# A change to a kernel

A Trainium2 kernel in raw Bass. Each change is traced through the code before it is run; then its result is given, and at the end why.

## The kernel

This version passes the check below. Parts that the changes do not touch are left out, as marked.

~~~python
from contextlib import ExitStack
import concourse.bass as bass
from concourse import mybir
fp32 = mybir.dt.float32
bf16 = mybir.dt.bfloat16
u32 = mybir.dt.uint32
ALU = mybir.AluOpType
ACT = mybir.ActivationFunctionType
AX = mybir.AxisListType
P = 128
B, C = 16, 256
NG, GB = 4, 4
GT = GB * P
# ... lines 14 to 16 left out
T = 256
NE, EH = 8, 352
NH = -(-EH // P)
# ... lines 20 to 23 left out
EPS = 1e-5
STACK = 60
def width(i, n):
    return min(P, n - i * P)
class Chain:
    def __init__(self, eng, sem, start=0):
        self.eng, self.sem, self.start, self.n = eng, sem, start, 0
    def do(self, ins):
        ins.then_inc(self.sem, 1)
        self.n += 1
        return self.n
    def wait(self, n=None):
        self.eng.wait_ge(self.sem, self.start + (self.n if n is None else n))
def flamingo_kernel(nc, x, ctx, mask, g_xattn, g_ffn, time_decay, time_first, gate_wT, up_wT, down_wT,
                    gate_s, up_s, down_s, wqT, bq, wkT, bk, wvT, bv, Wg, W1, W3, W2, sw1, sw3, sw2, out):
    stack_scr = nc.dram_tensor("stack_scr", [B, 2, STACK * HEADS, T], bf16).ap()
    mask_scr = nc.dram_tensor("mask_scr", [9, B, T], bf16).ap()
# ... lines 41 to 46 left out
    with ExitStack() as keep:
        def sb(name, shape, dt=fp32, where=keep):
            return where.enter_context(nc.sbuf_tensor(name, shape, dt))
        def sem(name, where=keep):
            return where.enter_context(nc.semaphore(name))
        psum = keep.enter_context(nc.psum_tensor("psum", [P, 8 * 512], fp32))
        bank = [psum[:, i * 512:(i + 1) * 512] for i in range(8)]
        X = sb("X", [P, B, C])
        ident = sb("ident", [P, P])
        tg = sb("tg", [P, 4])
        neghalf = sb("neghalf", [P, GB])
        stats = sb("stats", [P, GB, 6])
        mv = sb("mv", [P, GB, 2])
        veps = sb("veps", [P, GB])
        rstd = sb("rstd", [P, GB])
        wsh1 = sb("wsh1", [P, 2, EH])
        wsh3 = sb("wsh3", [P, 2, EH])
        wsh2 = sb("wsh2", [P, NH, C])
        wgt = sb("wgt", [P, 2, 32])
        wq = sb("wq", [P, P])
        wk = sb("wk", [P, P])
        wv = sb("wv", [P, P])
        bqk = sb("bqk", [P, 2])
        bvb = sb("bvb", [P, P])
        maskT = sb("maskT", [P, 2, B])
        zeros = sb("zeros", [P, 2 * (C + 1)])
        space_w = sb("space_w", [P, 4 * INTER + NI * C])
        space_a = sb("space_a", [P, 4, 2 * GT])
        gw = space_w[:, 0:2 * INTER].rearrange("p (h i) -> p h i", h=2)
        uw = space_w[:, 2 * INTER:4 * INTER].rearrange("p (h i) -> p h i", h=2)
        dw = space_w[:, 4 * INTER:].rearrange("p (i c) -> p i c", c=C)
        Z4 = space_w[:, 0:B * ROW].rearrange("p (b c) -> p b c", c=ROW)
# ... lines 79 to 84 stand in the diff
        rstd4 = sb("rstd4", [P, B])
        m_ln = sem("m_ln")
        m_var = sem("m_var")
        m_rstd = sem("m_rstd")
        m_z4 = sem("m_z4")
        m_z4T = sem("m_z4T")
# ... lines 91 to 96 stand in the diff
            eng.sem_inc(s_alone[{nc.sync: "sp", nc.vector: "dve", nc.tensor: "pe", nc.gpsimd: "pool"}[eng]], 1)
        def layer_norm_stats(ch, src, n, stats=stats, mv=mv, veps=veps):
            for i in range(n):
                last = ch.do(ch.eng.bn_stats(stats[:, i, :], src(i)))
            ch.wait(last)
            alone(ch.eng)
            for i in range(n):
                last = ch.do(ch.eng.bn_aggr(mv[:, i, :], stats[:, i, :]))
            ch.wait()
            return ch.eng.tensor_scalar(veps[:, 0:n], mv[:, 0:n, 1], EPS, None, ALU.add)
        def layer_norm_steps(ch, src, dst, n, s_var, s_rstd, nth):
            layer_norm_stats(ch, src, n).then_inc(s_var, 1)
            ch.eng.wait_ge(s_rstd, nth)
            for i in range(n):
                last = ch.eng.tensor_scalar(dst(i), src(i), mv[:, i, 0:1], rstd[:, i:i + 1],
                                            ALU.subtract, ALU.mult)
                if i < n - 1:
                    ch.do(last)
            return last
        LN_STEPS = lambda n: n + n + n - 1
# ... lines 117 to 144 stand in the diff
                last = pe.transpose(to[:, b * P:(b + 1) * P], Z4[:, GB * g + b, h * P:(h + 1) * P], ident[:])
            last.then_inc(m_z4T, 1)
        def gu_shared(pe, g, i, side, first=False):
            m = width(i, EH)
            if not first and side == 0:
                pe.wait_ge(m_h, NH * (g - 1) + i + 1)
            for h in range(2):
                last = pe.matmul(bank[2 * i + side][0:m, :], (wsh1, wsh3)[side][:, h, i * P:i * P + m],
# ... lines 153 to 158 stand in the diff
        with ExitStack() as part:
            wkv = part.enter_context(ExitStack())
            def sbp(name, shape, dt=fp32):
                return sb(name, shape, dt, part)
            def sbw(name, shape, dt=fp32):
                return sb(name, shape, dt, wkv)
            def semp(name):
                return sem(name, part)
            at_one = []
            def primed(name):
                at_one.append(semp(name))
                return at_one[-1]
# ... lines 171 to 178 stand in the diff
            MB = sbp("MB", [P, NS, T])
            Z3 = sbp("Z3", [P, T])
            QK = sbp("QK", [P, 2 * T])
            PARTS = sbp("PARTS", [P, 6, T], bf16)
# ... lines 183 to 198 left out
            DEC = sbw("DEC", [P, 2, GT])
            mrow = sbw("mrow", [B, T])
            mfine = sbw("mfine", [P, B * T // P])
            mtmp = sbw("mtmp", [P, 3, B * T // P])
            mparts = sbw("mparts", [P, 3, 3, B * T // P], bf16)
            onesb = sbw("onesb", [B, T], bf16)
# ... lines 205 to 215 left out
            SA = sbw("SA", [P, 2, GT])
            SB = sbw("SB", [P, 2, GT])
            NUM = sbw("NUM", [P, 2, GT])
            DEN = sbw("DEN", [P, 2, GT])
            Y = sbw("Y", [P, 2, GT])
# ... lines 221 to 280 left out
            DB = [bank[6], bank[7]]
            after_wkv = []
            after_ln3 = []
            def later(count):
                return not isinstance(count, int) or count > 0
            def pe_wkv_in(pe, g, h, WB=WB):
                n = 2 * g + h
                before = 2 if n == 2 else 2 * n
# ... lines 289 to 292 left out
                if later(n - 1):
                    pe.wait_ge(s_exp, before)
# ... lines 295 to 299 left out
                if later(n - 1):
                    pe.wait_ge(s_pab, before)
# ... lines 302 to 305 left out
            def pe_keys_values(pe, u):
                j, side = divmod(u, 2)
                if u == 0:
                    pe.wait_ge(s_wkv, 32)
                if side == 0 and j % 2 == 0:
# ... lines 311 to 313 left out
                if side == 0:
# ... lines 315 to 322 left out
            def act_keys_values(act, u):
                j, side = divmod(u, 2)
                act.wait_ge(s_pr, u + 1)
                if side == 0:
                    act.activation(KR[:, 2 * j:2 * j + 2, :].rearrange("p b t -> p (b t)"), KV[0][:, :], ACT.Identity,
                                   bias=bqk[:, 1:2]).then_inc(s_keep, 1)
                else:
                    act.activation(VR[:, 2 * j:2 * j + 2, :, :].rearrange("p b s c -> p (b s c)"), KV[1][:, :],
# ... lines 331 to 346 left out
            def dve_scans(dve, g, h):
                n = 2 * g + h
                flat = lambda t: t[:, h, :, :].rearrange("p b t -> p (b t)")
                dve.tensor_tensor_scan(out=SB[:, h, :], data0=DEC[:, h, :], data1=flat(EA), initial=0.0,
                                       op0=ALU.mult, op1=ALU.add).then_inc(s_scan, 1)
                dve.wait_ge(s_pab, 2 * n + 1)
                dve.tensor_tensor_scan(out=SA[:, h, :], data0=DEC[:, h, :], data1=flat(PA), initial=0.0,
                                       op0=ALU.mult, op1=ALU.add).then_inc(s_scan, 1)
            def pool_sums(pool, g, h):
# ... lines 356 to 360 left out
                pool.tensor_tensor(DEN[:, h, :], SB[:, h, :], flat(EB), ALU.add).then_inc(s_den, 1)
                pool.wait_ge(s_scan, 2 * n + 2)
                pool.tensor_tensor(NUM[:, h, :], SA[:, h, :], flat(PB), ALU.add).then_inc(s_num, 1)
# ... lines 364 to 381 left out
            def dve_x1(dve, g, WB=WB):
                for k in range(2):
                    dve.wait_ge(s_yT, 2 * g + k + 1)
                    xs = X[:, bass.ds(GB * g + 2 * k, 2), :].rearrange("p b c -> p (b c)")
                    dve.scalar_tensor_tensor(out=xs, in0=WB[k][:, :], scalar=tg[:, 0:1], in1=xs,
                                             op0=ALU.mult, op1=ALU.add).then_inc(s_x1, 1)
# ... lines 388 to 404 left out
            def pool_rstd1(pool, g):
                pool.wait_ge(s_var1, 2 * g + 2)
                pool.tensor_tensor(rstd1[:, :], veps1[:, :], neghalf[:, 0:GB], ALU.pow).then_inc(s_rstd1, 1)
# ... lines 408 to 410 left out
            def act_z1(act, g):
                act.wait_ge(s_shift1, g)
                act.wait_ge(s_kT, 2 * g)
                for i in range(GB):
                    last = act.activation(Z1[:, i, :], xt_tile(g)(i), ACT.Identity, bias=shift1[:, i:i + 1],
                                          scale=rstd1[:, i:i + 1])
# ... lines 417 to 436 left out
            def pe_gu(pe, g, i, sides=(0, 1)):
                for side in sides:
# ... lines 439 to 442 left out
                    to, w = bank[2 * (i % 2) + side], (gw, uw)[side]
# ... lines 444 to 450 left out
                    last.then_inc((s_gate, s_gu)[side], 1)
            def columns(i):
                return slice(0, HALF_T if i == NI - 1 else GT)
            def act_tanh(act, g, i):
                n = columns(i)
                act.wait_ge(s_gate, NI * g + i + 1)
                act.activation(TH[:, i % 2, n], bank[2 * (i % 2)][:, n], ACT.Tanh, scale=hgs[:, i:i + 1]).then_inc(s_th, 1)
# ... lines 458 to 471 left out
            def pe_down(pe, g, j, DB, between=None):
# ... lines 473 to 475 left out
                to = [DB[f][:, j * C:(j + 1) * C] for f in range(2)]
# ... lines 477 to 489 left out
            def dve_x2(dve, g, DB, ks=(0, 1)):
                for k in ks:
                    dve.wait_ge(s_dn, 1 + 2 * g + k + 1)
                    xs = X[:, bass.ds(GB * g + 2 * k, 2), :].rearrange("p b c -> p (b c)")
                    dve.scalar_tensor_tensor(out=xs, in0=DB[k][:, :], scalar=tg[:, 2:3], in1=xs,
                                             op0=ALU.mult, op1=ALU.add).then_inc(s_x2, 1)
# ... lines 496 to 499 left out
            def pe_proj_q(pe, g, k, to=bank[7]):
                pe.wait_ge(a_z3, GB * g + k + 1)
                pe.matmul(to[:, 0:T], wq[:], Z3[:], start=True, stop=True).then_inc(a_proj, 1)
            def dve_z3(dve, b):
                dve.wait_ge(a_rstd, b // GB + 1 if isinstance(b, int) else NG)
# ... lines 505 to 510 left out
            def act_qk(act, b, of=bank[7]):
# ... lines 512 to 514 left out
                act.activation(QK[:, 0:T], of[:, 0:T], ACT.Identity, bias=bqk[:, 0:1]).then_inc(a_qk, 1)
# ... lines 516 to 529 left out
            def pool_query(pool, g, k):
                b = GB * g + k
                pool.wait_ge(a_qk, b + 1)
                pool.tensor_tensor(QK[:, 0:T], QK[:, 0:T], MB[:, k, :], ALU.mult).then_inc(a_masked, 1)
# ... lines 534 to 540 left out
            def sp_mask(sp, g, k):
                sp.dma_start(MB[:, k, :], mask[bass.ds(GB * g + k, 1), :].broadcast_to([P, T])).then_inc(a_cx[k], 16)
            def sp_store(sp, g, k):
# ... lines 544 to 546 left out
                to = stack_scr[bass.ds(b, 1), :, 0:6 * P, :].rearrange("o q (r c) t -> (o c) q r t", c=P)
                for side, block, parts in ((0, 0, (0, 3)), (1, 0, (3, 6)), (0, 3, (0, 2)), (1, 3, (4, 6)),
                                           (0, 5, (0, 1)), (1, 5, (5, 6))):
                    lo, hi = parts
# ... lines 551 to 563 left out
            def dve_one_of_last(dve, ch, i):
# ... lines 565 to 572 left out
                dve.tensor_scalar(veps3[:, GB * G3:B], mv3[:, GB * G3:B, 1], EPS, None, ALU.add).then_inc(a_var, 1)
            def pool_power3(pool, g):
                pool.wait_ge(a_var, g + 1)
                pool.tensor_tensor(rstd3[:, GB * g:GB * (g + 1)], veps3[:, GB * g:GB * (g + 1)], neghalf[:, 0:GB],
                                   ALU.pow).then_inc(a_rstd, 1)
# ... lines 578 to 580 left out
            with nc.Block() as block:
                @block.sync
                def _(sp):
# ... lines 584 to 596 left out
                    sp.dma_start(mfine[:], mask.rearrange("b (c t) -> (b c) t", t=B * T // P)).then_inc(s_mask, 16)
# ... lines 598 to 651 left out
                def _(act):
# ... lines 653 to 660 left out
                    act.activation(tg[:], gates[:], ACT.Tanh).then_inc(s_act0, 1)
                    act.activation(tdx[:], td[:], ACT.Exp).then_inc(s_act0, 1)
                    act.wait_ge(s_act0, 2)
                    act.activation(decay[:], tdx[:], ACT.Exp, scale=-1.0).then_inc(s_act0, 1)
# ... lines 665 to 696 left out
                def _(pool):
                    pool.memset(neghalf[:], -0.5).then_inc(s_pool0, 1)
# ... lines 699 to 791 left out
                def _(dve):
# ... lines 793 to 832 left out
                    before = ch.n
# ... lines 834 to 870 left out
            with ExitStack() as att:
                def sbp(name, shape, dt=fp32):
                    return sb(name, shape, dt, att)
                def semp(name):
                    return sem(name, att)
# ... lines 876 to 903 left out
                a_x3 = semp("a_x3")
                a_mg = semp("a_mg")
                SBK = [bank[0], bank[1]]
                THIRDS = [n % 3 for n in range(HEADS - 1)] + [1]
# ... lines 908 to 913 left out
                def rows_of(h):
                    lo = 64 * (h // HALF)
# ... lines 916 to 926 left out
                def score_T(pe, k, q, st, m):
                    rows, h = rows_of(turned_head(q, m))
                    to = TBK3[THIRDS[turned_at(q, st, m // 2)]]
# ... lines 930 to 945 left out
                def pe_scores(pe, g, k, p, SBK):
# ... lines 947 to 950 left out
                    for tt in range(2):
                        for n in (2 * p, 2 * p + 1):
                            last = score(pe, k, n, tt, SBK[(HEADS * (GB * g + k) + n) % 3])
# ... lines 954 to 962 left out
                def pe_both(pe, to_score, to_turn, p):
                    i, st = p // 2, p % 2
                    for n, half in ((2 * p, 1), (2 * p + 1, 0)):
                        to = SBK3[THIRDS[n]]
                        if first(GB * to_turn[0] + to_turn[1]) and p == 0:
                            pe.wait_ge(s_x2, 1 + 2 * G3 + n + 1)
                        score_bank(pe, *to_score, n)
                        score(pe, to_score[1], n, 0, to)
                        turned_bank(pe, *to_turn, i, st, half)
                        score_T(pe, to_turn[1], i, st, 2 * half)
                        score(pe, to_score[1], n, 1, to).then_inc(a_s, 1)
# ... lines 974 to 978 left out
                def pe_pv(pe, g, k, i, st):
# ... lines 980 to 985 left out
                    for m in range(4):
                        j = column_of(i, m)
                        last = pe.matmul(PVB[32 * j:32 * j + 32, (m // 2) * T:(m // 2 + 1) * T],
# ... lines 989 to 1003 left out
                def pool_z3(pool, pch, b):
                    pool.wait_ge(a_rstd, b // GB + 1 if isinstance(b, int) else NG)
                    pool.wait_ge(a_proj, b)
                    pch.do(pool.tensor_tensor(Z3[:], xb(b), mv3[:, bass.ds(b, 1), 0].broadcast_to([P, T]), ALU.subtract))
                    pch.wait()
                    pool.tensor_tensor(Z3[:], Z3[:], rstd3[:, bass.ds(b, 1)].broadcast_to([P, T]), ALU.mult).then_inc(a_z3, 1)
                def dve_reduce(dve, g, k, n, SBK=None):
# ... lines 1011 to 1014 left out
                    src = SBK[(HEADS * b + n) % 3] if SBK else SBK3[THIRDS[n]]
# ... lines 1016 to 1030 left out
                def dve_x3(dve, b):
                    dve.wait_ge(a_yo, b + 1)
                    dve.tensor_tensor(xb(b), xb(b), MISC[:, 0:T], ALU.add).then_inc(a_x3, 1)
                def act_nm(act, b):
# ... lines 1035 to 1037 left out
                    act.activation(NM[:], MISC[0:2 * HEADS, 0:P], ACT.Copy, scale=-1.0).then_inc(a_nm, 1)
# ... lines 1039 to 1053 left out
                def pool_vp(pool, pch, g, k):
# ... lines 1055 to 1057 left out
                    pch.do(pool.tensor_tensor(VF[:, :, :], VR[:, bass.ds(b, 1), :, :].rearrange("p b s c -> p (b s) c"),
                                              bvb[:, :].unsqueeze(1).broadcast_to([P, 2, P]), ALU.add))
# ... lines 1060 to 1067 left out
                def pool_np(pool, pch, b):
# ... lines 1069 to 1072 left out
                    for r in range(2):
                        if r > 0:
                            pch.wait()
                        pch.do(pool.tensor_tensor(NP[:, r, :], NM[:], nil, ALU.add))
# ... lines 1077 to 1082 left out
                def sp_fill(sp, g, k):
                    b = GB * g + k
                    sp.wait_ge(a_scr, 16 * N_STORE * (b + 1))
                    alone(sp)
                    if later(b - 3):
                        sp.wait_ge(a_s, HEADS * (b - 1) + 1)
                        alone(sp)
# ... lines 1090 to 1093 left out
                def sp_max_store(sp, g, k):
                    b = GB * g + k
                    sp.wait_ge(a_np, b + 1)
                    alone(sp)
                    sp.dma_start(max_scr[k % 2].rearrange("r p c -> p r c"), NP[:, :, :]).then_inc(a_mscr, 16)
                def sp_max_fill(sp, g, k):
                    sp.wait_ge(a_mscr, 16 * (GB * g + k + 1))
                    alone(sp)
                    for half in range(2):
                        lo = 64 * half + STACK - 3
                        sp.dma_start(QKA[lo:lo + 3, k, 0, :, :],
                                     max_scr[k % 2, :, HEADS * half:HEADS * (half + 1), :].rearrange("r (h t) c -> r h (t c)", t=2))\
                          .then_inc(a_mx[k], 16)
                def tail(b, p):
                    return 8 * (b - (B - 2)) + p if isinstance(b, int) and b >= B - 2 else None
                def first(b):
                    return isinstance(b, int) and b == 0
                def there(b, ahead=0):
                    return not isinstance(b, int) or 0 <= b + ahead < B
                FIRST_B = 3
                def turns(eng, slot, ch, sem_, per_batch):
# ... lines 1115 to 1118 left out
                    group = lambda g: Chain(eng, sem_, after + per_batch * GB * g) if ch else None
                    with eng.Fori(0, NG - 2) as g:
# ... lines 1121 to 1125 left out
                    for b in range(FIRST_B + GB * (NG - 2), B):
                        for p in range(8):
                            slot(ch_g, *divmod(b, GB), p)
                    for p in range(8):
# ... lines 1130 to 1136 stand in the diff
                    @block.sync
                    def _(sp):
                        for b in range(AHEAD_V):
# ... lines 1140 to 1142 left out
                            if b == 0:
                                sp.wait_ge(a_masked, 1)
                                alone(sp)
# ... lines 1146 to 1149 left out
                        def sp_batch(g, k):
# ... lines 1151 to 1155 left out
                            if there(b, 5):
                                sp.wait_ge(a_masked, b + 2)
                                alone(sp)
# ... lines 1159 to 1168 left out
                        for b in range(GB * (NG - 2) + 3, B):
                            sp_batch(*divmod(b, GB))
                    @block.scalar
                    def _(act):
# ... lines 1173 to 1186 left out
                        act_qk(act, AHEAD_Q)
                        act.wait_ge(s_dn, 1 + 2 * NG)
                        def slot(_, g, k, p):
# ... lines 1190 to 1195 stand in the diff
                                act_nm(act, b + 1)
                            if p == 7 and there(b, AHEAD_Z):
                                act_qk(act, b + AHEAD_Z)
# ... lines 1199 to 1202 left out
                    def _(pool):
                        pch = Chain(pool, a_pool)
# ... lines 1205 to 1221 left out
                        pool_rest(pool, AHEAD_V, 1)
                        pool_vp(pool, pch, 0, 2)
# ... lines 1224 to 1230 stand in the diff
                                pool_np(pool, pch, b + 1)
                            if p == 3 and isinstance(b, int) and b == 2:
# ... lines 1233 to 1241 left out
                    def _(pe):
# ... lines 1243 to 1254 left out
                        for i in range(1, NI):
                            for side in range(2):
                                pe_gu(pe, G3, i, (side,))
# ... lines 1258 to 1267 left out
                        def slot(_, g, k, p):
# ... lines 1269 to 1280 left out
                            if p == 0 and there(b, 1):
                                if there(b, AHEAD_Q):
                                    pe.wait_ge(a_qk, b + AHEAD_Q + 1)
                                else:
                                    pe.wait_ge(a_x3, b - 1)
                                pe_mxT(pe, *at(g, k, 1))
                            if p == 6 and there(b, AHEAD_Z):
                                if first(b):
                                    pe.wait_ge(a_nm, 2)
                                else:
                                    pe.wait_ge(a_x3, b)
                                pe_proj_q(pe, *at(g, k, AHEAD_Z))
                            if p == 3 and there(b, -1):
                                if there(b, 1):
                                    pe.wait_ge(a_nm, b + 2)
                                else:
                                    pe.wait_ge(a_x3, b - 1)
# ... lines 1298 to 1300 left out
                            if isinstance(b, int) and (b, p) in SHARED:
                                if (b, p) == (B - 1, 7):
                                    pe.wait_ge(m_zt, 2 * G3)
# ... lines 1304 to 1310 stand in the diff
                        fch = Chain(dve, s_dvech, after_wkv[0])
                        ln4 = Chain(dve, m_ln)
                        ch = Chain(dve, a_dve)
                        ln3 = Chain(dve, s_ln3, after_ln3[0])
                        def reduces(b, lo, hi):
                            for h in range(lo, hi):
# ... lines 1317 to 1333 left out
                        def slot(ch, g, k, p):
# ... lines 1335 to 1339 left out
                            if isinstance(b, int) and 8 * b + p in LAST_STATS:
# ... lines 1341 to 1343 left out
                            if p == 4 and there(b, -1):
                                dve_y(dve, ch, b - 1)
# ... lines 1346 to 1354 stand in the diff
        with ExitStack() as part:
            def sbp(name, shape, dt=fp32):
                return sb(name, shape, dt, part)
            def semp(name):
                return sem(name, part)
# ... lines 1360 to 1363 left out
            LT = sbp("LT", [P, GT])
# ... lines 1365 to 1376 left out
            nth = sbp("nth", [P, B])
# ... lines 1378 to 1387 left out
            POS = sbp("POS", [P, NE, B])
            pos = sbp("pos", [P, B])
# ... lines 1390 to 1398 stand in the diff
            XD = sbp("XD", [P, 2, 2, ROW])
            to_u = sbp("to_u", [P, NE, 2], u32)
            to_g = sbp("to_g", [P, NE, 2])
            XT = sbp("XT", [P, 2, 2, CAP])
# ... lines 1403 to 1409 stand in the diff
            m_lx = semp("m_lx")
            m_ex = semp("m_ex")
            m_oh = semp("m_oh")
            m_cum = semp("m_cum")
# ... lines 1414 to 1420 stand in the diff
            e_xd = [semp(f"e_xd{s}") for s in range(2)]
            e_xT = semp("e_xT")
            e_xt = semp("e_xt")
            e_gu = semp("e_gu")
            e_th = semp("e_th")
            e_h = semp("e_h")
# ... lines 1427 to 1432 left out
            with nc.Block() as block:
                @block.sync
                def _(sp):
# ... lines 1436 to 1441 left out
                    def load_w2(e, s):
                        sp.dma_start(WE2[:, s, 0:2, :], W2[bass.ds(e, 1), 0:2 * P, :]
                                     .rearrange("e (i p) c -> p (e i) c", p=P)).then_inc(e_w[s], 16)
                        sp.dma_start(WE2[0:EH - 2 * P, s, 2, :], W2[bass.ds(e, 1), 2 * P:EH, :]
# ... lines 1446 to 1458 left out
                    with sp.Fori(0, NE // 2 - 1) as e2:
                        for s in range(2):
                            e = 2 * e2 + s
                            sp.wait_ge(e_xT, e + 1)
                            alone(sp)
                            sp.wait_ge(m_id, 2 * (e + 1))
                            alone(sp)
                            load_tokens(e + 2, s)
                            sp.wait_ge(e_gu, NH * e + NH)
                            alone(sp)
                            load_w13(e + 2, s)
                            sp.wait_ge(e_dn, 1 + 2 * (e + 1))
                            alone(sp)
                            load_w2(e + 2, s)
                    for s in range(2):
                        sp.wait_ge(e_sc[s], 2 * 16 * (NE // 2))
# ... lines 1475 to 1480 stand in the diff
                    pool.memset(carry[:, :, 1:B], 1.0).then_inc(m_pool, 1)
                    pool.iota(rev[:], pattern=[[0, B], [-1, NE]], base=NE, channel_multiplier=0).then_inc(m_pool, 1)
                    pool.iota(tok[:], pattern=[[P, B]], base=0, channel_multiplier=1).then_inc(m_pool, 1)
                    pool.wait_ge(m_pool, 6)
                    pool.tensor_copy(revf[:], rev[:]).then_inc(m_pool, 1)
# ... lines 1486 to 1492 stand in the diff
                                                in_=Z4[:, t, :], in_offset=None).then_inc(m_scat, 16)
                    pool.wait_ge(m_stored, 16 * NG)
                    for e in range(NE):
                        s = e % 2
                        for a in range(2):
                            pool.wait_ge(e_oe, 1 + 2 * e + a + 1)
                            alone(pool)
                            pool.indirect_dma_start(out=out_rows, out_offset=bass.IndirectOffsetOnAxis(ap=to_u[:, e, a:a + 1], axis=0),
# ... lines 1501 to 1524 stand in the diff
                    def tanh_expert(e, i, first=False):
                        m = width(i, EH)
                        act.wait_ge(e_gu, NH * e + i + 1)
                        if not first:
                            act.wait_ge(e_h, NH * (e - 1) + i + 1)
                        act.activation(TH[0:m, i, 0:CAP], bank[i][0:m, 0:CAP], ACT.Tanh, scale=0.5).then_inc(e_th, 1)
                    def result(e):
# ... lines 1532 to 1535 left out
                        for a in range(2):
                            act.wait_ge(e_dn, 1 + 2 * e + a + 1)
                            act.activation(OE[:, s, a, :], bank[6 + a][:, 0:C], ACT.Copy,
                                           scale=to_g[:, e, a:a + 1]).then_inc(e_oe, 1)
                    act.wait_ge(m_h, NH * NG)
                    turn_tokens(0, 0)
                    for i in range(NH):
                        tanh_expert(0, i, first=True)
# ... lines 1544 to 1553 left out
                def _(pe):
                    def down_shared(g):
                        pe.wait_ge(m_xs, 1 + 2 * g)
                        for k in range(2):
                            for b in range(2):
                                t = 2 * k + b
                                for i in range(NH):
                                    if t == 0 and i in (0, NH - 1):
                                        pe.wait_ge(m_h, NH * g + (NH - 1 if i == 0 else NH))
                                    m = width(i, EH)
                                    last = pe.matmul(bank[6 + k][:, b * C:(b + 1) * C], HS[0:m, g % 2, i, t * P:(t + 1) * P],
# ... lines 1565 to 1602 stand in the diff
                        if not isinstance(e, int) or e > 0:
                            pe.wait_ge(e_xt, e)
                        for h in range(2):
# ... lines 1606 to 1609 left out
                    def gu_expert(e2, s, i, first=False):
                        e = 2 * e2 + s
                        m = width(i, EH)
# ... lines 1613 to 1615 left out
                        if not first:
                            pe.wait_ge(e_h, NH * (e - 1) + i + 1)
                        for w, lo in ((WE1, 0), (WE3, CAP)):
                            for h in range(2):
                                last = pe.matmul(bank[i][0:m, lo:lo + CAP], w[:, s, h, i * P:i * P + m],
                                                 XT[:, s, h, :], start=(h == 0), stop=(h == 1))
                        last.then_inc(e_gu, 1)
                    def down_expert(e, s):
                        pe.wait_ge(e_oe, 1 + 2 * e)
                        for a in range(2):
                            for i in range(NH):
                                if a == 0 and i in (0, NH - 1):
                                    pe.wait_ge(e_h, NH * e + (NH - 1 if i == 0 else NH))
                                m = width(i, EH)
# ... lines 1630 to 1636 stand in the diff
                    pe.wait_ge(m_xs, 1 + 2 * NG)
                    def step(e2, s, last=False):
                        e = 2 * e2 + s
# ... lines 1640 to 1647 left out
                        for s in range(2):
                            step(e2, s)
                    step(NE // 2 - 1, 0, last=True)
# ... lines 1651 to 1671 stand in the diff
                    dve.wait_ge(m_lb, 1)
                    ch.do(dve.tensor_copy(L[:, :, :].rearrange("p (g b) e -> p b g e", g=NG),
# ... lines 1674 to 1689 left out
                    ch.do(dve.tensor_reduce(sml[:], LX[:], axis=AX.X, op=ALU.add))
# ... lines 1691 to 1695 left out
                    ch.do(dve.tensor_tensor_scan(out=flat2(INC), data0=flat2(carry), data1=flat2(TOT), initial=0.0,
                                                 op0=ALU.mult, op1=ALU.add))
# ... lines 1698 to 1700 left out
                    ch.do(dve.tensor_tensor(flat2(POS), flat2(POS), bank[6][:, 0:NE * B], ALU.add))
                    ch.wait()
                    dve.sem_inc(m_pos, 1)
                    hidden_shared(ch, 1, 0)
                    ch.do(dve.tensor_tensor(key[:], OH[:], POS[:].rearrange("p e b -> p b e"), ALU.mult))
                    ch.wait()
                    ch.do(dve.tensor_reduce(pos[:], key[:], axis=AX.X, op=ALU.add))
# ... lines 1708 to 1712 left out
                    ch.do(dve.tensor_scalar(room[:], cnt[:], -1.0, float(CAP), ALU.mult, ALU.add))
                    ch.do(dve.tensor_reduce(nth[:], over[:, :, :].rearrange("p e b -> p b e"), axis=AX.X, op=ALU.add))
                    ch.wait()
                    ch.do(dve.tensor_tensor_scan(out=upto[:], data0=carry[:, 0, 1:1 + NE], data1=room[:], initial=0.0,
                                                 op0=ALU.mult, op1=ALU.add))
# ... lines 1718 to 1721 left out
                    ch.do(dve.tensor_tensor(key[:], by_e(upto), over_e(nth), ALU.is_le))
# ... lines 1723 to 1725 left out
                    ch.do(dve.tensor_reduce(spill[:], key[:], axis=AX.X, op=ALU.add))
                    ch.wait()
                    ch.do(dve.tensor_tensor(spill[:], spill[:], nth[:], ALU.add))
                    ch.do(dve.tensor_scalar(flat[:], kmax[:], -float(CAP), float(SLOTS), ALU.mult, ALU.add))
                    ch.wait()
                    ch.do(dve.tensor_tensor(flat[:], flat[:], pos[:], ALU.add))
# ... lines 1732 to 1736 left out
                    ch.do(dve.tensor_tensor(flat[:], flat[:], spill[:], ALU.add))
# ... lines 1738 to 1742 left out
                    def add_shared(g):
                        for k in range(2):
                            dve.wait_ge(m_dn, 1 + 2 * g + k + 1)
                            xs = X[:, bass.ds(GB * g + 2 * k, 2), :].rearrange("p b c -> p (b c)")
                            dve.scalar_tensor_tensor(out=xs, in0=bank[6 + k], scalar=tg[:, 3:4], in1=xs,
                                                     op0=ALU.mult, op1=ALU.add).then_inc(m_xs, 1)
# ... lines 1749 to 1758 stand in the diff
                        m = width(i, EH)
                        dve.wait_ge(e_th, NH * e + i + 1)
                        ch.do(dve.scalar_tensor_tensor(out=H1[0:m, i, 0:CAP], in0=TH[0:m, i, 0:CAP], scalar=1.0,
                                                       in1=bank[i][0:m, 0:CAP], op0=ALU.add, op1=ALU.mult))
# ... lines 1763 to 1765 left out
                        dve.scalar_tensor_tensor(out=HE[0:m, i, :], in0=H1[0:m, i, 0:CAP], scalar=0.5,
                                                 in1=bank[i][0:m, CAP:2 * CAP], op0=ALU.mult, op1=ALU.mult).then_inc(e_h, 1)
                    ch = Chain(dve, m_dve, before)
                    for e in range(NE):
# ... lines 1770 to 1773 left out
                        for i in range(NH):
                            hidden_expert(ch, e, i)
def kernel(**inputs):
# ... lines 1777 to 1781 left out
    column = lambda v: v.reshape(-1, P).T
    by_dim = _np.arange(P).reshape(HEADS, HD).T.reshape(-1)
    laid = {
        "x": a["x"], "ctx": a["ctx_2048"], "mask": a["mask_Bx1x2048_fk1"].reshape(B, T),
        "g_xattn": a["g_xattn"], "g_ffn": a["g_ffn"],
        "time_decay": column(a["L0_xattn_time_decay"]), "time_first": column(a["L0_xattn_time_first"]),
        "gate_wT": a["L0_ffn_gate_w"].T, "up_wT": a["L0_ffn_up_w"].T, "down_wT": a["L0_ffn_down_w"].T,
        "gate_s": a["L0_ffn_gate_s"], "up_s": a["L0_ffn_up_s"], "down_s": a["L0_ffn_down_s"],
        "wqT": a["L1_xattn_Wq"][by_dim].T, "bq": column(a["L1_xattn_bq"][by_dim]),
        "wkT": a["L1_xattn_Wk"][by_dim].T, "bk": column(a["L1_xattn_bk"][by_dim]),
        "wvT": a["L1_xattn_Wv"].T, "bv": a["L1_xattn_bv"],
# ... lines 1793 to 1804 left out
~~~

## The check

Each version is built for the chip and then run in the instruction-level simulator with its race detector on. The run must end, and the outputs must be finite and agree with the reference within bounds. A version can fail by a data race, a semaphore race, a deadlock, NaN or inf, wrong values, a read of memory that it has not written, or a refusal by the build. The simulator fills memory that was never written with NaN and refuses most reads of bytes that still belong to an earlier tile.

## Change 1, to the kernel above

~~~diff
--- before.py
+++ after.py
@@ -79,6 +79,12 @@
         Z2 = space_a[:, 0, :].rearrange("p (b c) -> p b c", b=GB)
         ZT, TH, H1 = (space_a[:, i, :].rearrange("p (h t) -> p h t", h=2) for i in (1, 2, 3))
         ZT4 = space_a[:, :, :].rearrange("p a t -> p (a t)").rearrange("p (h t) -> p h t", h=2)
+        KR = sb("KR", [P, B, T])
+        VR = sb("VR", [P, B, 2, P])
+        SH = KR[:, :, :].rearrange("p b t -> p (b t)")
+        THS = SH[:, 0:NH * GT].rearrange("p (i t) -> p i t", i=NH)
+        H1S = SH[:, NH * GT:2 * NH * GT].rearrange("p (i t) -> p i t", i=NH)
+        HS = VR[:, :, :, :].rearrange("p b s c -> p (b s c)")[:, 0:2 * NH * GT].rearrange("p (f i t) -> p f i t", f=2, i=NH)
         stats4 = sb("stats4", [P, B, 6])
         mv4 = sb("mv4", [P, B, 2])
         veps4 = sb("veps4", [P, B])
@@ -91,6 +97,8 @@
         m_zt = sem("m_zt")
         m_gu = sem("m_gu")
         m_h = sem("m_h")
+        m_th = sem("m_th")
+        m_dve = sem("m_dve")
         s_late = sem("s_late")
         s_alone = {e: sem(f"s_alone_{e}") for e in ("sp", "dve", "pe", "pool")}
         def alone(eng):
@@ -117,28 +125,31 @@
         def power_step(eng, n, s_var, s_rstd, nth):
             eng.wait_ge(s_var, nth)
             eng.tensor_tensor(rstd[:, 0:n], veps[:, 0:n], neghalf[:, 0:n], ALU.pow).then_inc(s_rstd, 1)
-        def dve_statistics(ch, g):
-            tiles = range(GB * g, GB * (g + 1))
+        LAST = range(B - 1, B)
+        OTHERS = range(GB * (NG - 1), B - 1)
+        def tiles_of(g):
+            return range(GB * g, GB * (g + 1))
+        def dve_statistics(ch, tiles):
+            lo, hi = tiles[0], tiles[-1] + 1
             for t in tiles:
                 ch.do(ch.eng.bn_stats(stats4[:, t, :], X[:, t, :]))
             ch.wait()
             for t in tiles:
                 ch.do(ch.eng.bn_aggr(mv4[:, t, :], stats4[:, t, :]))
             ch.wait()
-            ch.eng.tensor_scalar(veps4[:, GB * g:GB * (g + 1)], mv4[:, GB * g:GB * (g + 1), 1], EPS, None, ALU.add)\
-                .then_inc(m_var, 1)
-        def dve_normalise(dve, g):
-            dve.wait_ge(m_rstd, g + 1)
-            for t in range(GB * g, GB * (g + 1)):
+            ch.eng.tensor_scalar(veps4[:, lo:hi], mv4[:, lo:hi, 1], EPS, None, ALU.add).then_inc(m_var, 1)
+        def dve_normalise(dve, tiles, nth):
+            dve.wait_ge(m_rstd, nth)
+            for t in tiles:
                 last = dve.tensor_scalar(Z4[:, t, 0:C], X[:, t, :], mv4[:, t, 0:1], rstd4[:, t:t + 1],
                                          ALU.subtract, ALU.mult)
             last.then_inc(m_z4, 1)
-        def pool_power4(pool, g):
-            pool.wait_ge(m_var, g + 1)
-            pool.tensor_tensor(rstd4[:, GB * g:GB * (g + 1)], veps4[:, GB * g:GB * (g + 1)], neghalf[:, :],
-                               ALU.pow).then_inc(m_rstd, 1)
-        def pe_turn4(pe, g, h, to):
-            pe.wait_ge(m_z4, g + 1)
+        def pool_power4(pool, tiles, nth):
+            lo, hi = tiles[0], tiles[-1] + 1
+            pool.wait_ge(m_var, nth)
+            pool.tensor_tensor(rstd4[:, lo:hi], veps4[:, lo:hi], neghalf[:, 0:hi - lo], ALU.pow).then_inc(m_rstd, 1)
+        def pe_turn4(pe, g, h, to, nth):
+            pe.wait_ge(m_z4, nth)
             if g > 0:
                 pe.wait_ge(m_zt, 2 * g + h - 1)
             for b in range(GB):
@@ -153,6 +164,20 @@
                                  ZT4[:, h, bass.ds(GT * g, GT)], start=(h == 0), stop=(h == 1))
             if side == 1:
                 last.then_inc(m_gu, 1)
+        def tanh_shared(act, g, i, first=False):
+            m = width(i, EH)
+            act.wait_ge(m_gu, NH * g + i + 1)
+            if not first:
+                act.wait_ge(m_h, NH * (g - 1) + i + 1)
+            act.activation(THS[0:m, i, :], bank[2 * i][0:m, :], ACT.Tanh, scale=0.5).then_inc(m_th, 1)
+        def hidden_shared(ch, g, i):
+            m = width(i, EH)
+            ch.eng.wait_ge(m_th, NH * g + i + 1)
+            ch.do(ch.eng.scalar_tensor_tensor(out=H1S[0:m, i, :], in0=THS[0:m, i, :], scalar=1.0,
+                                              in1=bank[2 * i][0:m, :], op0=ALU.add, op1=ALU.mult))
+            ch.wait()
+            ch.eng.scalar_tensor_tensor(out=HS[0:m, g % 2, i, :], in0=H1S[0:m, i, :], scalar=0.5,
+                                        in1=bank[2 * i + 1][0:m, :], op0=ALU.mult, op1=ALU.mult).then_inc(m_h, 1)
         def dve_turn4(dve, g, h, to):
             dve.wait_ge(m_z4T, 2 * g + h + 1)
             dve.tensor_copy(ZT4[:, h, GT * g:GT * (g + 1)], to).then_inc(m_zt, 1)
@@ -171,8 +196,6 @@
             hgs = sbp("hgs", [P, NI])
             hgu = sbp("hgu", [P, NI])
             HP = sbp("HP", [P, 8, GT])
-            KR = sbp("KR", [P, B, T])
-            VR = sbp("VR", [P, B, 2, P])
             NS = GB
             G3 = NG - 1
             HALF = HEADS // 2
@@ -1130,7 +1153,7 @@
                         slot(ch_g, NG, 0, p)
                 PRO = [bank[4], bank[5], bank[6]]
                 DB = [bank[0], bank[1]]
-                LN4, TURN4 = 3, 9
+                LN4, TURN4, MOST4 = 3, 9, 16
                 SHARED = {(B - 1, 7): [(0, 0)], (B, 0): [(0, 1)], (B, 1): [(1, 0), (1, 1)], (B, 4): [(2, 0)]}
                 LAST_STATS = [2, 4, 10, 12, 18]
                 with nc.Block() as block:
@@ -1190,6 +1213,8 @@
                             b = GB * g + k
                             if p == 1 and there(b, -1):
                                 act_av(act, b - 1)
+                            if isinstance(b, int) and b == B and p in (2, 5):
+                                tanh_shared(act, 0, p // 3, first=True)
                             if there(b):
                                 act_exp(act, g, k, p // 2, p % 2)
                             if p == 0 and there(b, 1):
@@ -1224,7 +1249,9 @@
                         def slot(pch, g, k, p):
                             b = GB * g + k
                             if tail(b, p) in range(LN4, LN4 + G3):
-                                pool_power4(pool, tail(b, p) - LN4)
+                                pool_power4(pool, tiles_of(tail(b, p) - LN4), tail(b, p) - LN4 + 1)
+                            if tail(b, p) == MOST4:
+                                pool_power4(pool, OTHERS, NG)
                             if p == 0 and there(b, AHEAD_Q):
                                 pool_masked(pool, *at(g, k, AHEAD_Q))
                             if p == 1 and there(b, 1):
@@ -1304,7 +1331,7 @@
                                 for piece, side in SHARED[(b, p)]:
                                     gu_shared(pe, 0, piece, side, first=True)
                             if tail(b, p) in range(TURN4, TURN4 + 2 * G3):
-                                pe_turn4(pe, *divmod(tail(b, p) - TURN4, 2), SBK[(tail(b, p) - TURN4) % 2])
+                                pe_turn4(pe, *divmod(tail(b, p) - TURN4, 2), SBK[(tail(b, p) - TURN4) % 2], (tail(b, p) - TURN4) // 2 + 1)
                         turns(pe, slot, None, None, 0)
                     @block.vector
                     def _(dve):
@@ -1346,9 +1373,21 @@
                             if p == 5 and there(b, -1):
                                 dve_x3(dve, b - 1)
                             if tail(b, p) in range(LN4, LN4 + G3):
-                                dve_statistics(ln4, tail(b, p) - LN4)
+                                dve_statistics(ln4, tiles_of(tail(b, p) - LN4))
                             if tail(b, p) in range(LN4 + 1, LN4 + 1 + G3):
-                                dve_normalise(dve, tail(b, p) - LN4 - 1)
+                                dve_normalise(dve, tiles_of(tail(b, p) - LN4 - 1), tail(b, p) - LN4)
+                            if tail(b, p) == MOST4:
+                                dve.wait_ge(a_x3, B - 1)
+                                alone(dve)
+                                dve_statistics(ln4, OTHERS)
+                            if tail(b, p) == MOST4 + 1:
+                                dve_normalise(dve, OTHERS, NG)
+                            if tail(b, p) == MOST4 + 2:
+                                hidden_shared(Chain(dve, m_dve), 0, 0)
+                            if tail(b, p) == MOST4 + 5:
+                                dve.wait_ge(a_x3, B)
+                                alone(dve)
+                                dve_statistics(ln4, LAST)
                             if tail(b, p) in range(TURN4, TURN4 + 2 * G3):
                                 dve_turn4(dve, *divmod(tail(b, p) - TURN4, 2), SBK[(tail(b, p) - TURN4) % 2])
                         turns(dve, slot, ch, a_dve, 1)
@@ -1390,9 +1429,7 @@
             keepm = sbp("keepm", [P, B])
             flat = sbp("flat", [P, B])
             flat_u = sbp("flat_u", [P, B], u32)
-            TH = sbp("THs", [P, NH, GT])
-            H1 = sbp("H1s", [P, NH, GT])
-            HS = sbp("HS", [P, 2, NH, GT])
+            TH, H1 = THS, H1S
             WE1 = sbp("WE1", [P, 2, 2, EH])
             WE3 = sbp("WE3", [P, 2, 2, EH])
             WE2 = sbp("WE2", [P, 2, NH, C])
@@ -1403,7 +1440,6 @@
             HE = sbp("HE", [P, NH, CAP])
             OE = sbp("OE", [P, 2, 2, C])
             m_pool = semp("m_pool")
-            m_dve = semp("m_dve")
             m_lg = semp("m_lg")
             m_lt = semp("m_lt")
             m_lb = semp("m_lb")
@@ -1414,7 +1450,6 @@
             m_pos = semp("m_pos")
             m_flat = semp("m_flat")
             m_scat = semp("m_scat")
-            m_th = semp("m_th")
             m_dn = primed("m_dn")
             m_xs = primed("m_xs")
             e_w = [semp(f"e_w{s}") for s in range(2)]
@@ -1475,6 +1510,7 @@
                     sp.wait_ge(m_stored, 16 * NG)
                 @block.gpsimd
                 def _(pool):
+                    pool_power4(pool, LAST, NG + 1)
                     pool.memset(ones[:], 1.0).then_inc(m_pool, 1)
                     pool.memset(tri[:], 1.0).then_inc(m_pool, 1)
                     pool.memset(carry[:, :, 0:1], 0.0).then_inc(m_pool, 1)
@@ -1486,7 +1522,6 @@
                     pool.tensor_copy(Z4[:, :, C], tok[:]).then_inc(m_pool, 1)
                     pool.affine_select(out=tri[:], in_=tri[:], compare_op=ALU.is_gt, fill=0.0, base=0,
                                        pattern=[[1, P]], channel_multiplier=-1).then_inc(m_pool, 1)
-                    pool_power4(pool, NG - 1)
                     pool.wait_ge(m_flat, 2)
                     for t in range(B):
                         pool.indirect_dma_start(out=dispatched, out_offset=bass.IndirectOffsetOnAxis(ap=flat_u[:, t:t + 1], axis=0),
@@ -1501,24 +1536,17 @@
                                                     in_=OE[:, s, a, :], in_offset=None, compute_op=ALU.add).then_inc(e_sc[s], 16)
                 @block.scalar
                 def _(act):
-                    def tanh_shared(g, i, first=False):
-                        m = width(i, EH)
-                        act.wait_ge(m_gu, NH * g + i + 1)
-                        if not first:
-                            act.wait_ge(m_h, NH * (g - 1) + i + 1)
-                        act.activation(TH[0:m, i, :], bank[2 * i][0:m, :], ACT.Tanh, scale=0.5).then_inc(m_th, 1)
-                    for i in range(NH):
-                        tanh_shared(0, i, first=True)
-                    tanh_shared(1, 0)
+                    tanh_shared(act, 0, 2, first=True)
                     act.wait_ge(m_lg, 1)
                     act.activation(LT[:], bank[6], ACT.Copy).then_inc(m_lt, 1)
+                    tanh_shared(act, 1, 0)
                     act.wait_ge(m_lx, 1)
                     act.activation(flat2(LX), flat2(LX), ACT.Exp).then_inc(m_ex, 1)
-                    tanh_shared(1, 1)
-                    tanh_shared(1, 2)
+                    tanh_shared(act, 1, 1)
+                    tanh_shared(act, 1, 2)
                     with act.Fori(2, NG) as g:
                         for i in range(NH):
-                            tanh_shared(g, i)
+                            tanh_shared(act, g, i)
                     def turn_tokens(e, s):
                         act.wait_ge(e_xT, e + 1)
                         act.activation(XT[:, s, :, :].rearrange("p h t -> p (h t)"), bank[4], ACT.Copy).then_inc(e_xt, 1)
@@ -1565,38 +1593,38 @@
                                                      wsh2[0:m, i, :], start=(i == 0), stop=(i == NH - 1))
                             last.then_inc(m_dn, 1)
                     gu_shared(pe, 0, 2, 1, first=True)
-                    for side in range(2):
-                        gu_shared(pe, 1, 0, side)
                     for h in range(2):
-                        pe_turn4(pe, NG - 1, h, bank[6 + h])
+                        pe_turn4(pe, NG - 1, h, bank[6 + h], NG + 1)
+                    gu_shared(pe, 1, 0, 0)
                     pe.wait_ge(m_zt, 2 * NG)
                     for h in range(2):
                         for g in range(NG):
                             last = pe.matmul(bank[6][32 * g:32 * g + 32, :], wgt[:, h, :], ZT4[:, h, GT * g:GT * (g + 1)],
                                              start=(h == 0), stop=(h == 1))
                     last.then_inc(m_lg, 1)
-                    gu_shared(pe, 1, 1, 0)
+                    gu_shared(pe, 1, 0, 1)
                     pe.wait_ge(m_lt, 1)
                     for b in range(GB):
                         last = pe.transpose(bank[7][:, b * P:(b + 1) * P], LT[:, b * P:(b + 1) * P], ident[:])
                     last.then_inc(m_lb, 1)
-                    gu_shared(pe, 1, 1, 1)
-                    gu_shared(pe, 1, 2, 0)
+                    for side in range(2):
+                        gu_shared(pe, 1, 1, side)
                     pe.wait_ge(m_oh, 1)
                     pe.wait_ge(m_pool, 9)
                     pe.matmul(bank[6][:, 0:NE * B], tri[:], flat2(OHB), start=True, stop=True)
                     pe.matmul(bank[6][:, NE * B:2 * NE * B], ones[:], flat2(OHB), start=True, stop=True).then_inc(m_cum, 1)
-                    gu_shared(pe, 1, 2, 1)
+                    for side in range(2):
+                        gu_shared(pe, 1, 2, side)
                     pe.wait_ge(m_pos, 1)
                     down_shared(0)
-                    for g in range(1, NG - 1):
-                        for side in range(2):
-                            gu_shared(pe, g + 1, 0, side)
-                        down_shared(g)
-                        for i in range(1, NH):
+                    for side in range(2):
+                        gu_shared(pe, 2, 0, side)
+                    down_shared(1)
+                    for g, pieces in ((2, range(1, NH)), (NG - 1, range(NH))):
+                        for i in pieces:
                             for side in range(2):
-                                gu_shared(pe, g + 1, i, side)
-                    down_shared(NG - 1)
+                                gu_shared(pe, g, i, side)
+                    down_shared(2)
                     def turn_tokens(e2, s):
                         e = 2 * e2 + s
                         pe.wait_ge(e_xd[s], 16 * (e2 + 1))
@@ -1630,7 +1658,9 @@
                                 last = pe.matmul(bank[6 + a][:, 0:C], HE[0:m, i, a * P:(a + 1) * P],
                                                  WE2[0:m, s, i, :], start=(i == 0), stop=(i == NH - 1))
                             last.then_inc(e_dn, 1)
+                    pe.wait_ge(m_h, NH * NG)
                     turn_tokens(0, 0)
+                    down_shared(NG - 1)
                     for i in range(NH):
                         gu_expert(0, 0, i, first=True)
                     turn_tokens(0, 1)
@@ -1651,21 +1681,11 @@
                     down_expert(NE - 1, 1)
                 @block.vector
                 def _(dve):
-                    ch = Chain(dve, m_dve)
-                    def hidden_shared(ch, g, i):
-                        m = width(i, EH)
-                        dve.wait_ge(m_th, NH * g + i + 1)
-                        ch.do(dve.scalar_tensor_tensor(out=H1[0:m, i, :], in0=TH[0:m, i, :], scalar=1.0,
-                                                       in1=bank[2 * i][0:m, :], op0=ALU.add, op1=ALU.mult))
-                        ch.wait()
-                        dve.scalar_tensor_tensor(out=HS[0:m, g % 2, i, :], in0=H1[0:m, i, :], scalar=0.5,
-                                                 in1=bank[2 * i + 1][0:m, :], op0=ALU.mult, op1=ALU.mult).then_inc(m_h, 1)
-                    dve_statistics(Chain(dve, m_ln, (NG - 1) * 2 * GB), NG - 1)
-                    hidden_shared(ch, 0, 0)
-                    dve_normalise(dve, NG - 1)
+                    ch = Chain(dve, m_dve, 1)
+                    hidden_shared(ch, 0, 1)
+                    dve_normalise(dve, LAST, NG + 1)
                     for h in range(2):
                         dve_turn4(dve, NG - 1, h, bank[6 + h])
-                    hidden_shared(ch, 0, 1)
                     hidden_shared(ch, 0, 2)
                     dve.wait_ge(m_pool, 9)
                     over_e = lambda v: v[:, :].unsqueeze(2).broadcast_to([P, B, NE])
@@ -1749,10 +1769,11 @@
                     add_shared(0)
                     for i in range(1, NH):
                         hidden_shared(ch, 1, i)
-                    for g in range(1, NG - 1):
-                        add_shared(g)
+                    add_shared(1)
+                    for g in (2, NG - 1):
                         for i in range(NH):
-                            hidden_shared(ch, g + 1, i)
+                            hidden_shared(ch, g, i)
+                    add_shared(2)
                     add_shared(NG - 1)
                     before = ch.n
                     def hidden_expert(ch, e, i):
~~~

### Trace

1. Hunks in order.
 - KR and VR move from the middle part to `keep`. THS and H1S become views of KR, HS a view of VR.
 - `m_th` and `m_dve` move to `keep`.
 - The LN4 helpers take `tiles` and `nth`. The last group splits into OTHERS (12..14) and LAST (15).
 - `tanh_shared` and `hidden_shared` are hoisted.
 - MOST4 = 16. ACT runs tanh (0,0) and (0,1) in the attention block.
 - Pool and DVE run the OTHERS steps there. DVE also runs `hidden_shared(…,0,0)` and the LAST statistics.
 - The last part drops its own TH, H1, HS and two semaphores. Pool, ACT, PE and DVE orders change, and the DVE chain becomes `Chain(dve, m_dve, 1)`.

2. Do the views fit? KR and VR have 16*256 = 4096 elements per partition. THS takes 0..1535, H1S takes 1536..3071, HS takes 0..3071 of VR. These are batches 0..11; batches 12..15 stay untouched. The first overwrite is ACT's at b = 16, p = 2, long after batches 0 and 1 were masked. The exact lines that read KR are left out, so only the distance is visible. Space: `keep` gains 32 KiB, the middle part loses 32, and the last part loses 24 KiB (TH 6, H1 6, HS 12), a net +8 KiB there. The total cannot be formed, since INTER is not printed. The middle part already held KR, VR and the 16 KiB HP, so nothing points to an overflow.

3. Slot arithmetic. `tail(b, p)` is 8*(b-14)+p, so 16 is (16,0), 17 is (16,1), 18 is (16,2), 21 is (16,5). The closing `slot(ch_g, NG, 0, p)` for p in 0..7 reaches all of them. Statistics 0, 1, 2 give m_var 3, OTHERS gives 4, LAST gives 5. Pool waits 4 (`OTHERS, NG`) and 5 (`LAST, NG + 1`). `dve_normalise` waits m_rstd 1..3, then 4, then 5. m_z4 ends at 5, and PE waits `NG + 1`. The counts agree. `ln4` is one Chain object for all statistics (8*3 + 6 + 2 increments), so its values run on correctly.

4. Is X ready for OTHERS and LAST? At (16,0) `dve.wait_ge(a_x3, B - 1)` is met by `dve_x3(dve, 14)` at (15,5). At (16,5) `dve_x3(dve, b - 1)` with b = 16 precedes the wait for 16 in the same slot. Both close.

5. Does ACT's early tanh hang? `tanh_shared(act, 0, 0)` wants m_gu 1, from piece 0 side 1 at PE slot (16,0). `tanh_shared(act, 0, 1)` at p = 5 wants 2, from (16,1). PE's wait at (16,3) is a_x3 >= 15, met earlier. DVE at (16,2) waits m_th 1, given by ACT in its own p = 2. Bank 0 was written only after `pe.wait_ge(m_zt, 2 * G3)`, so turn copies from bank 0 are complete. No cycle.

6. PE order in the last block.
 - `gu_shared(pe, 0, 2, 1)` gives m_gu 3. The turn of group 3 uses banks 6 and 7 and waits m_z4 5. DVE supplies that after `hidden_shared(ch, 0, 1)`, whose m_th 2 comes from the attention block.
 - `gu_shared(pe, 1, 0, 0)` waits m_h 1, already met. m_zt 8 then frees bank 6 for the logits.
 - ACT's `tanh_shared(act, 1, 0)` wants m_gu 4, from `gu_shared(pe, 1, 0, 1)`, which precedes PE's m_lt wait. So m_lx and m_ex are reachable.
 - gu of group 1 pieces 1 and 2 wait m_h 2 and 3, supplied by DVE before the router work.

7. The later groups. `down_shared(1)` waits m_xs 3, from `add_shared(0)`. gu(3,0..2) wait m_h 7, 8, 9, from hidden(2,·), which follow `add_shared(1)`. hidden(3,·) overwrite HS half 1 after `add_shared(1)` saw m_dn of group 1. `down_shared(2)` follows gu(3,·). `down_shared(3)` waits m_xs 7 = 1 + 2*3, met by `add_shared(2)`. `pe.wait_ge(m_h, NH * NG)` precedes the token turn into bank 4, which gu(3,2) had used. No hang appears.

8. Chain counts on `m_dve`. In attention `hidden_shared(Chain(dve, m_dve), 0, 0)` increments once: value 1. The last block opens `ch = Chain(dve, m_dve, 1)`, with start 1 and n 0. Its first do brings the semaphore to 2, and `wait` asks `self.start + self.n` = 2. Correct through the shared part.

9. The handover to the experts. The context line still says `before = ch.n`, and later `ch = Chain(dve, m_dve, before)`. Let N = ch.n at that line. The semaphore then stands at 1 + N, but the new chain starts at N. In the old code start was 0 and both were N. The new offset 1 is not in `before`.

10. What does that do to `hidden_expert`? For e = 0, i = 0, its `ch.do(...scalar_tensor_tensor(out=H1[0:m, i, 0:CAP]...))` takes the semaphore from N+1 to N+2. A chain wait would ask N + 1, already true before that instruction finishes. The next instruction reads `in0=H1[0:m, i, 0:CAP]`. For the second piece the wait asks N+2, met by the previous piece's write; the same lag holds to the last expert. Every wait is one short.

11. Does another line order the pair? Lines 1763 to 1765 are left out; the chain wait belongs there, and any other wait there would concern HE or e_dn of an earlier expert, not this H1 write. Could the same queue save it? The Trainium skill's page on the vector engine states that the DRAIN does not make a same-engine read-after-write safe without a semaphore, with stale reads measured. Nothing printed adjusts `ch.n` by one. The suspicion holds.

12. Ranking. No deadlock or count error was found before the experts. The stale chain start is certain on every schedule: the H1 write and its read by the next DVE instruction are unordered from the first expert piece. m_dve's increments all come from one ordered queue, so it shows as a data race on the H1 bytes rather than a semaphore race. The forecast is that the race detector stops the run there.

Verdict before the run: it fails with a data race (chance of passing: 4 in 100).

### Result

The version failed with a data race.

~~~text
RaceCondition: Single-core race (core 0)
READ(KR) without proper synchronization with prior op WRITE(KR) which is DVE instruction #708, but this READ is only synchronized with DVE instructions through #703.
Prior Instruction I-7353 : DVE TensorScalarPtr wait:S[e_th]>=1 out=[dt.float32@KR_set+1536:[[4096, 128], [1, 256]]] in=[dt.float32@KR_set:[[4096, 128], [1, 256]], 1, dt.float32@psum_set:[[4096, 128], [1, 256]]] op0=AluOpType.add reverse0=False op1=AluOpType.mult reverse1=False apply_transpose=False is_tensor_scalar_addr=False is_scalar_tensor_tensor=True is_tensor_tensor_scan=False negate_second_output=False  update:S[m_dve]++1
Current Instruction I-7356 : DVE TensorScalarPtr wait:S[m_dve]>=43 out=[dt.float32@HE_set:[[768, 128], [1, 256]]] in=[dt.float32@KR_set+1536:[[4096, 128], [1, 256]], 0.5, dt.float32@psum_set+256:[[4096, 128], [1, 256]]] op0=AluOpType.mult reverse0=False op1=AluOpType.mult reverse1=False apply_transpose=False is_tensor_scalar_addr=False is_scalar_tensor_tensor=True is_tensor_tensor_scan=False negate_second_output=False  update:S[e_h]++1
~~~

## Trying a fix

Steps 9 and 10 found this fault. The read I-7356 waits for m_dve >= 43, but the H1 write I-7353 raises m_dve to 44, because `before = ch.n` omits the start of `Chain(dve, m_dve, 1)`. The repair must carry `ch.start` into `before`.

~~~diff
--- before.py
+++ after.py
@@ -1776,5 +1776,5 @@
                     add_shared(2)
                     add_shared(NG - 1)
-                    before = ch.n
+                    before = ch.start + ch.n
                     def hidden_expert(ch, e, i):
                         m = width(i, EH)
~~~

With `before = ch.start + ch.n` the expert chain starts at the value the semaphore really has, so each wait in `hidden_expert` counts the H1 write just issued. No instruction, buffer or increment is added, so no count elsewhere and no space total moves. The remaining risk is a second fault in the expert part that the early stop hid, such as the reuse of KR and VR or of banks 4, 6 and 7; the trace found none, so a pass is likely. Chance of passing: 88 in 100.

The patched version passed the check.

The run confirms the repair in the simulator; the patched version was not run on a chip. The patch cures the fault: the first chain wait rises from 43 to 44, and no overlap or part of the change is given up. "each wait in `hidden_expert`" is too wide: `dve.wait_ge(e_th, NH * e + i + 1)` counts ACT's tanh, and the chain wait's own line is left out. No other printed place needs mending.

## Why change 1 failed

The deciding rule comes from the Trainium skill's vector engine page: the DRAIN does not make a same-engine read-after-write safe. Before the change, `ch = Chain(dve, m_dve)` began at 0 on a semaphore of that part, so `before = ch.n` was the true count. Whether a chip would read stale H1 columns here is not shown: the skill's stale tail is a different read, and this one starts at the first column.

The trace in hindsight. The forecast was right, and by the real cause. Steps 8 to 10 decided it, and they hold; the message makes their N equal to 42.

Recounted: the `m_ln` increments (24, 6 and 2), `m_var` up to 5, `m_xs` 7, the gu waits on `m_h` 7, 8, 9, and the net 8 KiB all hold.

Step 11 guessed at lines left out between the H1 write and its reader; the message settles it for the first piece by printing the reader's `m_dve` wait. Step 2 left the KR readers open, and the patched version passing the check settles that for the simulator.

To carry over. When a semaphore gains an increment in an earlier block and a chain gets a non-zero start, follow that offset into every later chain whose start is computed from the first chain's `n`, and compare its first wait with the semaphore's value just before the awaited write.
